# A change to a kernel

A Trainium2 kernel in Tile. Each change is traced through the code before it is run; then its result is given, and at the end why.

## The inputs

From the reference program:

~~~python
kernel_name = 'mk_gnn_resnorm_d2_gnn_r8_e5a633'
~~~

The reference program's inputs, by name, type and shape:

~~~text
x: float32 [6250, 256]
src: int32 [100000]
dst: int32 [100000]
L0_gnn_weight: float32 [512, 256]
L0_gnn_bias: float32 [256]
L1_gnn_W_gc: float32 [256, 256]
L1_gnn_b_gc: float32 [256]
L1_gnn_W_res: float32 [256, 256]
L1_gnn_b_res: float32 [256]
L1_gnn_Wg: float32 [256, 64]
L1_gnn_bg: float32 [64]
L1_gnn_w1: float32 [64, 256, 512]
L1_gnn_b1: float32 [64, 512]
L1_gnn_w2: float32 [64, 512, 256]
L1_gnn_b2: float32 [64, 256]
L1_gnn_gamma: float32 [256]
L1_gnn_beta: float32 [256]
~~~

## The kernel

This version passes the check below.

~~~python
from contextlib import ExitStack
import concourse.bass as bass
import concourse.tile as tile
from concourse import mybir
from concourse.bass import ds
from concourse.masks import make_identity
from concourse._compat import with_exitstack
F32 = mybir.dt.float32
BF16 = mybir.dt.bfloat16
I32 = mybir.dt.int32
AF = mybir.ActivationFunctionType
OP = mybir.AluOpType
AX = mybir.AxisListType
PSUM = bass.MemoryType.PSUM
DRAM = bass.MemoryType.DRAM
P = 128
N = 6250
D = 256
E = 100000
H = 512
NEXP = 64
CAP = 1024
EPS = 1e-5
NT = (N + P - 1) // P
NCH = (E + P - 1) // P
KCH = (NCH + P - 1) // P
ETAIL = E - (NCH - 1) * P
NBLK = (2 * N + NEXP * (P - 1)) // P
NSLOT = NBLK * P
OHB = 8
RB = 7
OUTSIDE = float(1 << 20)
def rows(t):
    return min(P, N - t * P)
@with_exitstack
def gnn_moe_kernel(
    ctx: ExitStack,
    tc: tile.TileContext,
    x,
    src,
    dst,
    L0_gnn_weight,
    L0_gnn_bias,
    L1_gnn_W_gc,
    L1_gnn_b_gc,
    L1_gnn_W_res,
    L1_gnn_b_res,
    L1_gnn_Wg,
    L1_gnn_bg,
    L1_gnn_w1,
    L1_gnn_b1,
    L1_gnn_w2,
    L1_gnn_b2,
    L1_gnn_gamma,
    L1_gnn_beta,
    out,
):
    nc = tc.nc
    def inclusive_sums(pool, start, n, tag):
        cur, step = start, 1
        while step < n:
            nxt = pool.tile([P, n], F32, name=f"{tag}_{step}")
            nc.vector.tensor_copy(nxt[:, :step], cur[:, :step])
            nc.vector.tensor_add(nxt[:, step:], cur[:, step:], cur[:, : n - step])
            cur, step = nxt, 2 * step
        return cur
    def ceil_div_p(pool, res, v, shape, tag):
        i = pool.tile(shape, I32, name=f"{tag}_i")
        nc.vector.tensor_scalar(i, v, float(P - 1), None, op0=OP.add)
        nc.vector.tensor_single_scalar(i, i, 7, op=OP.arith_shift_right)
        nc.vector.tensor_copy(res, i)
    dram = ctx.enter_context(tc.tile_pool(name="dram", bufs=1, space=DRAM))
    const = ctx.enter_context(tc.tile_pool(name="const", bufs=1))
    src_pad = dram.tile([NCH, P], I32, name="src_pad")
    dst_pad = dram.tile([NCH, P], I32, name="dst_pad")
    h_rows = dram.tile([N, D], F32, name="h_rows")
    disp = dram.tile([NSLOT, D], F32, name="disp")
    ffn = dram.tile([NSLOT, D], F32, name="ffn")
    ident = const.tile([P, P], F32, name="ident")
    make_identity(nc, ident)
    iota_p = const.tile([P, 1], F32, name="iota_p")
    nc.gpsimd.iota(iota_p, pattern=[[0, 1]], base=0, channel_multiplier=1,
                   allow_small_or_imprecise_dtypes=True)
    iota_row = const.tile([P, P], F32, name="iota_row")
    nc.gpsimd.iota(iota_row, pattern=[[1, P]], base=0, channel_multiplier=0,
                   allow_small_or_imprecise_dtypes=True)
    eps_col = const.tile([P, 1], F32, name="eps_col")
    nc.vector.memset(eps_col, EPS)
    ones = const.tile([P, P], F32, name="ones")
    nc.vector.memset(ones, 1.0)
    def bcast_row(v, n, tag):
        t = const.tile([P, n], F32, name=tag)
        nc.sync.dma_start(t, bass.AP(tensor=v.tensor, offset=v.offset, ap=[[0, P], [1, n]]))
        return t
    x1_all = const.tile([P, NT, D], F32, name="x1_all")
    xx_all = const.tile([P, NT, D], F32, name="xx_all")
    beta_b = bcast_row(L1_gnn_beta, D, "beta_b")
    gamma_b = bcast_row(L1_gnn_gamma, D, "gamma_b")
    with ExitStack() as gctx:
        gp = gctx.enter_context(tc.tile_pool(name="gp", bufs=1))
        acc = gp.tile([P, NT + 1, D + 1], F32, name="acc")
        acc_f = acc.rearrange("p t d -> p (t d)")
        nc.gpsimd.memset(acc, 0.0)
        hist = gp.tile([P, NT], F32, name="hist")
        nc.vector.memset(hist, 0.0)
        bias0_b = gp.tile([P, D], F32, name="bias0_b")
        bxx_b = gp.tile([P, D], F32, name="bxx_b")
        bxx2 = gp.tile([P, D], F32, name="bxx2")
        for t, v in ((bias0_b, L0_gnn_bias), (bxx_b, L1_gnn_b_gc), (bxx2, L1_gnn_b_res)):
            nc.scalar.dma_start(t, bass.AP(tensor=v.tensor, offset=v.offset, ap=[[0, P], [1, D]]))
        nc.vector.tensor_add(bxx_b, bxx_b, bxx2)
        w0 = gp.tile([P, 4, D], F32, name="w0")
        nc.scalar.dma_start(w0, L0_gnn_weight.rearrange("(k p) n -> p k n", p=P))
        wres = gp.tile([P, 2, D], F32, name="wres")
        nc.scalar.dma_start(wres, L1_gnn_W_res.rearrange("(k p) n -> p k n", p=P))
        wgc = gp.tile([P, 2, D], F32, name="wgc")
        nc.scalar.dma_start(wgc, L1_gnn_W_gc.rearrange("(k p) n -> p k n", p=P))
        cum = gp.tile([P, NT], F32, name="cum")
        dw = gp.tile([P, NT], F32, name="dw")
        wfirst = gp.tile([P, 1], F32, name="wfirst")
        ngrp = gp.tile([1, 1], I32, name="ngrp")
        with tc.tile_pool(name="pl", bufs=1) as pl:
            tail = pl.tile([1, 2, P - ETAIL], I32, name="tail")
            nc.vector.memset(tail[:, 0, :], 0)
            nc.vector.memset(tail[:, 1, :], -1)
            full = (NCH - 1) * P
            for k, (pad, v) in enumerate(((src_pad, src), (dst_pad, dst))):
                nc.sync.dma_start(pad[: NCH - 1, :], v[:full].rearrange("(c e) -> c e", e=P))
                nc.sync.dma_start(pad[NCH - 1 : NCH, :ETAIL], v[full:].rearrange("(c e) -> c e", c=1))
                nc.sync.dma_start(pad[NCH - 1 : NCH, ETAIL:], tail[:, k, :])
            ed = pl.tile([P, KCH, P], I32, name="ed")
            nc.vector.memset(ed[:, KCH - 1, :], -1)
            nfull = (KCH - 1) * P
            nc.sync.dma_start(ed[:, : KCH - 1, :], dst_pad[:nfull, :].rearrange("(k p) e -> p k e", p=P))
            nc.sync.dma_start(ed[: NCH - nfull, KCH - 1, :], dst_pad[nfull:, :])
            mx = pl.tile([P, KCH], F32, name="mx")
            nc.vector.tensor_reduce(mx, ed, AX.X, OP.max)
            neg = pl.tile([P, KCH, P], F32, name="neg")
            nc.vector.tensor_scalar(neg, ed, 0.0, 1e6, op0=OP.is_lt, op1=OP.mult)
            nc.vector.tensor_add(neg, neg, ed)
            mn = pl.tile([P, KCH], F32, name="mn")
            nc.vector.tensor_reduce(mn, neg, AX.X, OP.min)
            first = pl.tile([P, NT], F32, name="first")
            nc.vector.tensor_scalar(first, iota_row[:, :NT], float(P), None, op0=OP.mult)
            beyond = pl.tile([P, NT], F32, name="beyond")
            nc.vector.tensor_scalar(beyond, first, float(P), None, op0=OP.add)
            sh = [P, KCH, NT]
            cond = pl.tile(sh, F32, name="cond")
            nc.vector.tensor_tensor(cond, mn[:, :, None].to_broadcast(sh), beyond[:, None, :].to_broadcast(sh),
                                    op=OP.is_lt)
            cond2 = pl.tile(sh, F32, name="cond2")
            nc.vector.tensor_tensor(cond2, mx[:, :, None].to_broadcast(sh), first[:, None, :].to_broadcast(sh),
                                    op=OP.is_ge)
            nc.vector.tensor_mul(cond, cond, cond2)
            cid = pl.tile([P, 2, KCH], F32, name="cid")
            for k in range(KCH):
                nc.vector.tensor_scalar(cid[:, 0, k : k + 1], iota_p, float(k * P + 1), None, op0=OP.add)
            nc.vector.tensor_scalar(cid[:, 1, :], cid[:, 0, :], -1.0, float(NCH + 1), op0=OP.mult, op1=OP.add)
            ext = pl.tile([P, 2, NT], F32, name="ext")
            for s in range(2):
                nc.vector.tensor_mul(cond2, cond, cid[:, s, :, None].to_broadcast(sh))
                nc.vector.tensor_reduce(ext[:, s, :], cond2.rearrange("p k j -> p j k"), AX.X, OP.max)
            exta = pl.tile([P, 2, NT], F32, name="exta")
            nc.gpsimd.partition_all_reduce(exta.rearrange("p s j -> p (s j)"), ext.rearrange("p s j -> p (s j)"),
                                           P, bass.bass_isa.ReduceOp.max)
            lo = pl.tile([P, NT], F32, name="lo")
            nc.vector.tensor_scalar(lo, exta[:, 1, :], -1.0, float(NCH), op0=OP.mult, op1=OP.add)
            npair = pl.tile([P, NT], F32, name="npair")
            nc.vector.tensor_sub(npair, exta[:, 0, :], lo)
            nc.vector.tensor_scalar_max(npair, npair, 0.0)
            inc = inclusive_sums(pl, npair, NT, "pairs")
            nc.vector.tensor_copy(cum, inc)
            w = pl.tile([P, NT], F32, name="w")
            nc.vector.tensor_sub(w, lo, inc)
            nc.vector.tensor_add(w, w, npair)
            nc.vector.memset(dw, 0.0)
            nc.vector.tensor_sub(dw[:, : NT - 1], w[:, 1:], w[:, : NT - 1])
            nc.vector.tensor_copy(wfirst, w[:, 0:1])
            ceil_div_p(pl, ngrp, inc[0:1, NT - 1 : NT], [1, 1], "ngrp")
        n_groups = nc.values_load(ngrp[0:1, 0:1], min_val=0, max_val=(NT * NCH + P - 1) // P)
        def edge_pass(table, width, count):
            with ExitStack() as c:
                st = c.enter_context(tc.tile_pool(name="st", bufs=1))
                pr = c.enter_context(tc.tile_pool(name="pr", bufs=1))
                ohp = c.enter_context(tc.tile_pool(name="ohp", bufs=3))
                ps = c.enter_context(tc.tile_pool(name="ps", bufs=4, space=PSUM))
                ps1 = c.enter_context(tc.tile_pool(name="ps1", bufs=1, space=PSUM))
                nbuf = 8
                bufs = [st.tile([P, width], F32, name=f"rows{i}") for i in range(nbuf)]
                if width > D:
                    for b in bufs:
                        nc.vector.memset(b[:, D:], 1.0)
                bcol = st.tile([P, 1], F32, name="bcol")
                nc.vector.tensor_copy(bcol, iota_p)
                kinds = [("src", P, I32), ("dst", P, F32), ("til", 1, I32)]
                if count:
                    kinds += [("hi", P, BF16), ("lo", P, BF16)]
                nxt = {k: st.tile([p, P], d, name=f"nxt_{k}") for k, p, d in kinds}
                cur = {k: st.tile([p, P], d, name=f"cur_{k}") for k, p, d in kinds}
                if count:
                    iota_bf = st.tile([P, P], BF16, name="iota_bf")
                    nc.vector.tensor_copy(iota_bf, iota_row)
                def prepare():
                    le = pr.tile([P, NT], F32, name="le")
                    nc.vector.tensor_scalar(le, cum, bcol, None, op0=OP.is_le)
                    jf = pr.tile([P, 1], F32, name="jf")
                    nc.vector.tensor_reduce(jf, le, AX.X, OP.add)
                    nc.vector.tensor_mul(le, le, dw)
                    cf = pr.tile([P, 1], F32, name="cf")
                    nc.vector.tensor_reduce(cf, le, AX.X, OP.add)
                    nc.vector.tensor_scalar(cf, cf, bcol, wfirst, op0=OP.add, op1=OP.add)
                    ci = pr.tile([P, 1], I32, name="ci")
                    nc.vector.tensor_scalar(ci, cf, float(NCH - 1), 0.0, op0=OP.min, op1=OP.max)
                    j128 = pr.tile([P, 1], F32, name="j128")
                    nc.vector.tensor_scalar(j128, jf, float(P), None, op0=OP.mult)
                    nc.vector.tensor_scalar(bcol, bcol, float(P), None, op0=OP.add)
                    sg = pr.tile([P, P], I32, name="sg")
                    dg = pr.tile([P, P], I32, name="dg")
                    for g, pad in ((sg, src_pad), (dg, dst_pad)):
                        nc.gpsimd.indirect_dma_start(
                            out=g, out_offset=None, in_=pad,
                            in_offset=bass.IndirectOffsetOnAxis(ap=ci[:, 0:1], axis=0))
                    sf = pr.tile([P, P], F32, name="sf")
                    nc.scalar.copy(sf, sg)
                    dl = pr.tile([P, P], F32, name="dl")
                    nc.vector.tensor_scalar(dl, dg, j128, None, op0=OP.subtract)
                    pt = ps1.tile([P, 3, P], F32, name="pt")
                    nc.tensor.transpose(pt[:, 0, :], sf, ident)
                    nc.tensor.transpose(pt[:, 1, :], dl, ident)
                    nc.tensor.transpose(pt[:1, 2, :], jf, ident)
                    nc.vector.tensor_copy(nxt["src"], pt[:, 0, :])
                    nc.vector.tensor_copy(nxt["dst"], pt[:, 1, :])
                    nc.vector.tensor_copy(nxt["til"], pt[:1, 2, :])
                    if count:
                        ok = pr.tile([P, P], F32, name="ok")
                        nc.vector.tensor_scalar(ok, nxt["dst"], 0.0, None, op0=OP.is_ge)
                        nc.vector.scalar_tensor_tensor(ok, nxt["dst"], float(P), ok, op0=OP.is_lt, op1=OP.mult)
                        hi = pr.tile([P, P], I32, name="hi")
                        nc.vector.tensor_single_scalar(hi, nxt["src"], 7, op=OP.arith_shift_right)
                        lw = pr.tile([P, P], I32, name="lw")
                        nc.vector.tensor_single_scalar(lw, nxt["src"], P - 1, op=OP.bitwise_and)
                        nc.vector.scalar_tensor_tensor(ok, hi, 1.0, ok, op0=OP.add, op1=OP.mult)
                        nc.vector.tensor_scalar(nxt["hi"], ok, -1.0, None, op0=OP.add)
                        nc.vector.tensor_copy(nxt["lo"], lw)
                prepare()
                with tc.For_i(0, n_groups, 1):
                    for k, _, _ in kinds:
                        nc.vector.tensor_copy(cur[k], nxt[k])
                    prepare()
                    if count:
                        ph = ps1.tile([P, NT], F32, name="ph")
                    for k in range(P):
                        if k % OHB == 0:
                            sh = [P, OHB, P]
                            col = slice(k, k + OHB)
                            oh = ohp.tile(sh, F32, name="oh")
                            nc.vector.tensor_tensor(
                                oh, iota_row[:, None, :].to_broadcast(sh),
                                cur["dst"][:, col, None].to_broadcast(sh), op=OP.is_equal)
                            if count:
                                ohl = ohp.tile(sh, BF16, name="ohl")
                                nc.vector.tensor_tensor(
                                    ohl, iota_bf[:, None, :].to_broadcast(sh),
                                    cur["lo"][:, col, None].to_broadcast(sh), op=OP.is_equal)
                                sh2 = [P, OHB, NT]
                                ohh = ohp.tile(sh2, BF16, name="ohh")
                                nc.vector.tensor_tensor(
                                    ohh, iota_bf[:, None, :NT].to_broadcast(sh2),
                                    cur["hi"][:, col, None].to_broadcast(sh2), op=OP.is_equal)
                        r = bufs[k % nbuf]
                        nc.gpsimd.indirect_dma_start(
                            out=r[:, :D], out_offset=None, in_=table,
                            in_offset=bass.IndirectOffsetOnAxis(ap=cur["src"][:, k : k + 1], axis=0))
                        p = ps.tile([P, width], F32, name="p")
                        nc.tensor.matmul(p, oh[:, k % OHB, :], r, start=True, stop=True)
                        if count:
                            nc.tensor.matmul(ph, ohl[:, k % OHB, :], ohh[:, k % OHB, :],
                                             start=(k == 0), stop=(k == P - 1))
                        j = nc.vector.value_load(cur["til"][0:1, k : k + 1], min_val=0, max_val=NT)
                        a = acc_f[:, ds(j * (D + 1), width)]
                        nc.vector.tensor_add(a, a, p)
                    if count:
                        nc.vector.tensor_add(hist, hist, ph)
        edge_pass(x, D + 1, True)
        rdeg = gp.tile([P, NT], F32, name="rdeg")
        rsq_in = gp.tile([P, NT], F32, name="rsq_in")
        rsq_out = gp.tile([P, NT], F32, name="rsq_out")
        nc.vector.tensor_scalar_max(rdeg, acc[:, :NT, D], 1.0)
        nc.scalar.activation(rsq_in, rdeg, AF.Sqrt)
        nc.vector.reciprocal(rsq_in, rsq_in)
        nc.vector.reciprocal(rdeg, rdeg)
        nc.vector.tensor_scalar_max(rsq_out, hist, 1.0)
        nc.scalar.activation(rsq_out, rsq_out, AF.Sqrt)
        nc.vector.reciprocal(rsq_out, rsq_out)
        with ExitStack() as c:
            zp = c.enter_context(tc.tile_pool(name="zp", bufs=1))
            wk = c.enter_context(tc.tile_pool(name="wk", bufs=3))
            ps = c.enter_context(tc.tile_pool(name="psc", bufs=2, space=PSUM))
            zero = zp.tile([P, D], F32, name="zero")
            nc.vector.memset(zero, 0.0)
            dv = disp.rearrange("(p r) d -> p r d", p=P)
            step = 23
            for r0 in range(0, NBLK, step):
                r1 = min(r0 + step, NBLK)
                nc.sync.dma_start(dv[:, r0:r1, :], zero[:, None, :].to_broadcast([P, r1 - r0, D]))
            for t in range(NT):
                n = rows(t)
                xt = wk.tile([P, D], F32, name="xt")
                nc.scalar.dma_start(xt[:n], x[t * P : t * P + n, :])
                agg = wk.tile([P, D], F32, name="agg")
                nc.scalar.activation(agg[:n], acc[:n, t, :D], AF.Copy, scale=rdeg[:n, t : t + 1])
                xb = wk.tile([P, D], F32, name="xb")
                nc.gpsimd.tensor_add(xb[:n], xt[:n], bias0_b[:n])
                pt = ps.tile([P, 4, P], F32, name="pt")
                for k in range(4):
                    s = (xt, agg)[k // 2]
                    nc.tensor.transpose(pt[:, k, :n], s[:n, (k % 2) * P : (k % 2 + 1) * P], ident[:n, :n])
                tt = wk.tile([P, 4, P], F32, name="tt")
                nc.vector.tensor_copy(tt[:, :, :n], pt[:, :, :n])
                po = ps.tile([P, D], F32, name="po")
                for k in range(4):
                    nc.tensor.matmul(po[:n], tt[:, k, :n], w0[:, k, :], start=(k == 0), stop=(k == 3))
                sq = wk.tile([P, D], F32, name="sq")
                ss = wk.tile([P, 1], F32, name="ss")
                nc.scalar.activation(sq[:n], po[:n], AF.Square, accum_out=ss[:n])
                nc.scalar.activation(ss[:n], ss[:n], AF.Sqrt)
                rn = wk.tile([P, 1], F32, name="rn")
                nc.vector.reciprocal(rn[:n], ss[:n])
                z = wk.tile([P, D], F32, name="z")
                nc.vector.scalar_tensor_tensor(z[:n], po[:n], rn[:n], xb[:n], op0=OP.mult, op1=OP.add)
                bn = wk.tile([P, 6], F32, name="bn")
                nc.vector.bn_stats(bn[:n], z[:n])
                mv = wk.tile([P, 2], F32, name="mv")
                nc.vector.bn_aggr(mv[:n], bn[:n])
                sd = wk.tile([P, 1], F32, name="sd")
                nc.scalar.activation(sd[:n], mv[:n, 1:2], AF.Sqrt, bias=eps_col[:n])
                nc.vector.reciprocal(sd[:n], sd[:n])
                x1 = x1_all[:, t, :]
                nc.vector.tensor_scalar(x1[:n], z[:n], mv[:n, 0:1], sd[:n], op0=OP.subtract, op1=OP.mult)
                hh = wk.tile([P, D], F32, name="hh")
                nc.scalar.activation(hh[:n], x1[:n], AF.Copy, scale=rsq_out[:n, t : t + 1])
                nc.sync.dma_start(h_rows[t * P : t * P + n, :], hh[:n])
                nc.gpsimd.memset(acc[:, t, :], 0.0)
                pt2 = ps.tile([P, 2, P], F32, name="pt2")
                for k in range(2):
                    nc.tensor.transpose(pt2[:, k, :n], x1[:n, k * P : (k + 1) * P], ident[:n, :n])
                t2 = wk.tile([P, 2, P], F32, name="t2")
                nc.scalar.copy(t2[:, :, :n], pt2[:, :, :n])
                pr = ps.tile([P, D], F32, name="pr")
                for k in range(2):
                    nc.tensor.matmul(pr[:n], t2[:, k, :n], wres[:, k, :], start=(k == 0), stop=(k == 1))
                nc.vector.tensor_add(xx_all[:n, t, :], pr[:n], bxx_b[:n])
        edge_pass(h_rows, D, False)
        with ExitStack() as c:
            wk = c.enter_context(tc.tile_pool(name="wke", bufs=3))
            ps = c.enter_context(tc.tile_pool(name="pse", bufs=3, space=PSUM))
            for t in range(NT):
                n = rows(t)
                m = wk.tile([P, D], F32, name="m")
                nc.scalar.activation(m[:n], acc[:n, t, :D], AF.Copy, scale=rsq_in[:n, t : t + 1])
                pt = ps.tile([P, 2, P], F32, name="pt")
                for k in range(2):
                    nc.tensor.transpose(pt[:, k, :n], m[:n, k * P : (k + 1) * P], ident[:n, :n])
                mt = wk.tile([P, 2, P], F32, name="mt")
                nc.scalar.copy(mt[:, :, :n], pt[:, :, :n])
                pg = ps.tile([P, D], F32, name="pg")
                for k in range(2):
                    nc.tensor.matmul(pg[:n], mt[:, k, :n], wgc[:, k, :], start=(k == 0), stop=(k == 1))
                nc.vector.tensor_add(xx_all[:n, t, :], xx_all[:n, t, :], pg[:n])
    route = ctx.enter_context(tc.tile_pool(name="route", bufs=1))
    sel1 = route.tile([P, NT, NEXP], BF16, name="sel1")
    sel2 = route.tile([P, NT, NEXP], BF16, name="sel2")
    gate1 = route.tile([P, NT], F32, name="gate1")
    gate2 = route.tile([P, NT], F32, name="gate2")
    put1 = route.tile([P, NT], I32, name="put1")
    put2 = route.tile([P, NT], I32, name="put2")
    get1 = route.tile([P, NT], I32, name="get1")
    get2 = route.tile([P, NT], I32, name="get2")
    blk_exp = route.tile([1, 2 * P], I32, name="blk_exp")
    b1c = route.tile([P, 4, NBLK], F32, name="b1c")
    b2s = route.tile([NEXP, D], F32, name="b2s")
    nc.scalar.dma_start(b2s, L1_gnn_b2)
    with ExitStack() as c:
        rp = c.enter_context(tc.tile_pool(name="rp", bufs=1))
        wk = c.enter_context(tc.tile_pool(name="wkr", bufs=3))
        ps = c.enter_context(tc.tile_pool(name="psr", bufs=2, space=PSUM))
        wg = rp.tile([P, 2, NEXP], F32, name="wg")
        nc.sync.dma_start(wg, L1_gnn_Wg.rearrange("(k p) n -> p k n", p=P))
        bg_b = rp.tile([P, NEXP], F32, name="bg_b")
        nc.sync.dma_start(bg_b, bass.AP(tensor=L1_gnn_bg.tensor, offset=L1_gnn_bg.offset, ap=[[0, P], [1, NEXP]]))
        b1s = rp.tile([NEXP, H], F32, name="b1s")
        nc.sync.dma_start(b1s, L1_gnn_b1)
        lg = rp.tile([P, NT, NEXP], F32, name="lg")
        nc.vector.memset(lg[:, NT - 1, :], 0.0)
        for t in range(NT):
            n = rows(t)
            pt = ps.tile([P, 2, P], F32, name="pt")
            for k in range(2):
                nc.tensor.transpose(pt[:, k, :n], xx_all[:n, t, k * P : (k + 1) * P], ident[:n, :n])
            xt = wk.tile([P, 2, P], F32, name="xt")
            nc.scalar.copy(xt[:, :, :n], pt[:, :, :n])
            pl = ps.tile([P, NEXP], F32, name="pl")
            for k in range(2):
                nc.tensor.matmul(pl[:n], xt[:, k, :n], wg[:, k, :], start=(k == 0), stop=(k == 1))
            nc.vector.tensor_add(lg[:n, t, :], pl[:n], bg_b[:n])
        sh = [P, NT, NEXP]
        enum = rp.tile([P, NEXP], F32, name="enum")
        nc.vector.tensor_scalar(enum, iota_row[:, :NEXP], float(-NEXP), None, op0=OP.add)
        live = rp.tile([P, 1], F32, name="live")
        nc.vector.tensor_scalar(live, iota_p, float(rows(NT - 1)), None, op0=OP.is_lt)
        tmp = rp.tile(sh, F32, name="tmp")
        top = rp.tile([P, 2, NT], F32, name="top")
        at = rp.tile([P, NT], F32, name="at")
        for s, sel in enumerate((sel1, sel2)):
            nc.vector.tensor_reduce(top[:, s, :], lg, AX.X, OP.max)
            nc.vector.tensor_tensor(tmp, lg, top[:, s, :, None].to_broadcast(sh), op=OP.is_equal)
            nc.vector.tensor_mul(tmp, tmp, enum[:, None, :].to_broadcast(sh))
            nc.vector.tensor_reduce(at, tmp, AX.X, OP.min)
            nc.vector.tensor_tensor(sel, enum[:, None, :].to_broadcast(sh), at[:, :, None].to_broadcast(sh),
                                    op=OP.is_equal)
            if s == 0:
                nc.vector.scalar_tensor_tensor(lg, sel, -1e30, lg, op0=OP.mult, op1=OP.add)
        for sel in (sel1, sel2):
            nc.vector.tensor_scalar(sel[:, NT - 1, :], sel[:, NT - 1, :], live, None, op0=OP.mult)
        both = rp.tile(sh, BF16, name="both")
        nc.vector.tensor_add(both, sel1, sel2)
        ex = rp.tile([P, NT], F32, name="ex")
        nc.vector.tensor_sub(ex, top[:, 1, :], top[:, 0, :])
        nc.scalar.activation(ex, ex, AF.Exp)
        nc.vector.tensor_scalar(gate1, ex, 1.0, None, op0=OP.add)
        nc.vector.reciprocal(gate1, gate1)
        nc.vector.tensor_mul(gate2, gate1, ex)
        upper = rp.tile([P, P], BF16, name="upper")
        nc.vector.tensor_scalar(upper, iota_row, iota_p, None, op0=OP.is_gt)
        ones_bf = rp.tile([P, P], BF16, name="ones_bf")
        nc.vector.memset(ones_bf, 1.0)
        rank = rp.tile(sh, F32, name="rank")
        base = rp.tile([P, NT + 1, NEXP], F32, name="base")
        nc.vector.memset(base[:, 0, :], 0.0)
        for t0 in range(0, NT, RB):
            blk = slice(t0, t0 + RB)
            pb = ps.tile([P, RB, NEXP], F32, name="pb")
            nc.tensor.matmul(pb, upper, both[:, blk, :], start=True, stop=True)
            ptot = ps.tile([P, RB, NEXP], F32, name="ptot")
            nc.tensor.matmul(ptot, ones_bf, both[:, blk, :], start=True, stop=True)
            for t in range(RB):
                nc.vector.tensor_add(base[:, t0 + t + 1, :], base[:, t0 + t, :], ptot[:, t, :])
            nc.vector.tensor_add(rank[:, blk, :], pb, base[:, blk, :])
        kept = rp.tile([P, NEXP], F32, name="kept")
        nc.vector.tensor_scalar_min(kept, base[:, NT, :], float(CAP))
        nblk = rp.tile([P, NEXP], F32, name="nblk")
        ceil_div_p(rp, nblk, kept, [P, NEXP], "nblk")
        upto = inclusive_sums(rp, nblk, NEXP, "blks")
        begin = rp.tile([P, NEXP], F32, name="begin")
        nc.vector.tensor_sub(begin, upto, nblk)
        nc.vector.tensor_scalar(begin, begin, float(P), None, op0=OP.mult)
        nc.vector.tensor_scalar(tmp, rank, float(CAP), OUTSIDE, op0=OP.is_ge, op1=OP.mult)
        nc.vector.tensor_add(rank, rank, tmp)
        nc.vector.tensor_add(rank, rank, begin[:, None, :].to_broadcast(sh))
        slot = rp.tile([P, NT], F32, name="slot")
        fits = rp.tile([P, NT], F32, name="fits")
        for sel, gate, put, get in ((sel1, gate1, put1, get1), (sel2, gate2, put2, get2)):
            nc.vector.tensor_mul(tmp, rank, sel)
            nc.vector.tensor_reduce(slot, tmp, AX.X, OP.add)
            nc.vector.tensor_copy(put, slot)
            nc.vector.tensor_scalar(get, slot, float(NSLOT - 1), None, op0=OP.min)
            nc.vector.tensor_scalar(fits, slot, float(NSLOT), None, op0=OP.is_lt)
            nc.vector.tensor_mul(gate, gate, fits)
        puts = []
        for t in range(NT):
            n = rows(t)
            for put in (put1, put2):
                i = nc.gpsimd.indirect_dma_start(
                    out=disp, out_offset=bass.IndirectOffsetOnAxis(ap=put[:n, t : t + 1], axis=0),
                    in_=xx_all[:n, t, :], in_offset=None, bounds_check=NSLOT - 1, oob_is_err=False)
                for o in puts:
                    tc.declare_no_dep(i.ins, o.ins, reason="each token of each expert has a row of its own")
                puts.append(i)
        ebt = rp.tile([NEXP, 2 * P], F32, name="ebt")
        for half in range(2):
            bc = wk.tile([P, 1], F32, name="bc")
            nc.vector.tensor_scalar(bc, iota_p, float(half * P), None, op0=OP.add)
            le = wk.tile([P, NEXP], F32, name="le")
            nc.vector.tensor_scalar(le, upto, bc, None, op0=OP.is_le)
            eb = wk.tile([P, 1], F32, name="eb")
            nc.vector.tensor_reduce(eb, le, AX.X, OP.add)
            nc.vector.tensor_scalar_min(eb, eb, float(NEXP - 1))
            pe = ps.tile([P, 2, P], F32, name="pt")
            nc.tensor.transpose(pe[:1, 0, :], eb, ident)
            nc.vector.tensor_copy(blk_exp[:, half * P : (half + 1) * P], pe[:1, 0, :])
            nc.vector.tensor_scalar(le, iota_row[:, :NEXP], eb, None, op0=OP.is_equal)
            nc.tensor.transpose(pe[:NEXP, 1, :], le, ident)
            nc.vector.tensor_copy(ebt[:, half * P : (half + 1) * P], pe[:NEXP, 1, :])
        b1v = b1s.rearrange("e (m c) -> e c m", c=4)
        for hc in range(4):
            pb1 = ps.tile([P, NBLK], F32, name="pb")
            nc.tensor.matmul(pb1, b1v[:, hc, :], ebt[:, :NBLK], start=True, stop=True)
            nc.vector.tensor_copy(b1c[:, hc, :], pb1)
    with ExitStack() as c:
        wp = c.enter_context(tc.tile_pool(name="wp", bufs=4))
        wk = c.enter_context(tc.tile_pool(name="wkm", bufs=3))
        ps = c.enter_context(tc.tile_pool(name="psm", bufs=2, space=PSUM))
        c.enter_context(tc.manual_schedule(engines={mybir.EngineType.SP}))
        w1v = L1_gnn_w1.rearrange("e (p k) h -> e p (k h)", p=P)
        w2v = L1_gnn_w2.rearrange("e (p k) d -> e p (k d)", p=P)
        for b in range(NBLK):
            e = nc.sync.value_load(blk_exp[0:1, b : b + 1], min_val=0, max_val=NEXP - 1)
            w1t = wp.tile([P, 2 * H], F32, name="w1t")
            nc.sync.dma_start(w1t, w1v[ds(e, 1)].rearrange("o p f -> (o p) f"))
            w2t = wp.tile([P, 4 * D], F32, name="w2t")
            nc.sync.dma_start(w2t, w2v[ds(e, 1)].rearrange("o p f -> (o p) f"))
            xb = wk.tile([P, D], F32, name="xb")
            nc.scalar.dma_start(xb, disp[b * P : (b + 1) * P, :])
            xv = xb.rearrange("p (m c) -> p c m", c=2)
            pt = ps.tile([P, 2, P], F32, name="pt")
            for k in range(2):
                nc.tensor.transpose(pt[:, k, :], xv[:, k, :], ident)
            xt = wk.tile([P, 2, P], F32, name="xt")
            nc.vector.tensor_copy(xt, pt)
            w1m = w1t.rearrange("p (k m c) -> p k c m", k=2, c=4)
            ph = ps.tile([P, 4, P], F32, name="ph")
            for hc in range(4):
                for k in range(2):
                    nc.tensor.matmul(ph[:, hc, :], w1m[:, k, hc, :], xt[:, k, :], start=(k == 0), stop=(k == 1))
            h1 = wk.tile([P, 4, P], F32, name="h1")
            for hc in range(4):
                nc.scalar.activation(h1[:, hc, :], ph[:, hc, :], AF.Gelu, bias=b1c[:, hc, b : b + 1])
            po = ps.tile([P, D], F32, name="po")
            for hc in range(4):
                nc.tensor.matmul(po, h1[:, hc, :], w2t[:, hc * D : (hc + 1) * D], start=(hc == 0), stop=(hc == 3))
            ob = wk.tile([P, D], F32, name="ob")
            nc.vector.tensor_copy(ob, po)
            nc.gpsimd.dma_start(ffn[b * P : (b + 1) * P, :], ob)
    with ExitStack() as c:
        fp = c.enter_context(tc.tile_pool(name="fp", bufs=1))
        wk = c.enter_context(tc.tile_pool(name="wkf", bufs=4))
        ps = c.enter_context(tc.tile_pool(name="psf", bufs=2, space=PSUM))
        pacc = c.enter_context(tc.tile_pool(name="pacc", bufs=1, space=PSUM))
        total = pacc.tile([P, D], F32, name="total")
        for t in range(NT):
            n = rows(t)
            y = []
            for s, get in enumerate((get1, get2)):
                ys = wk.tile([P, D], F32, name=f"y{s}")
                nc.gpsimd.indirect_dma_start(
                    out=ys[:n], out_offset=None, in_=ffn,
                    in_offset=bass.IndirectOffsetOnAxis(ap=get[:n, t : t + 1], axis=0))
                y.append(ys)
            g = wk.tile([P, NEXP], F32, name="g")
            nc.vector.tensor_scalar(g[:n], sel1[:n, t, :], gate1[:n, t : t + 1], None, op0=OP.mult)
            nc.vector.scalar_tensor_tensor(g[:n], sel2[:n, t, :], gate2[:n, t : t + 1], g[:n],
                                           op0=OP.mult, op1=OP.add)
            pg = ps.tile([NEXP, P], F32, name="pg")
            nc.tensor.transpose(pg[:, :n], g[:n], ident[:n, :n])
            gt = wk.tile([NEXP, P], F32, name="gt")
            nc.scalar.copy(gt[:, :n], pg[:, :n])
            pb = ps.tile([P, D], F32, name="pb")
            nc.tensor.matmul(pb[:n], gt[:, :n], b2s, start=True, stop=True)
            yt = xx_all[:n, t, :]
            nc.vector.tensor_add(yt, yt, pb[:n])
            for ys, gate in zip(y, (gate1, gate2)):
                nc.vector.scalar_tensor_tensor(yt, ys[:n], gate[:n, t : t + 1], yt, op0=OP.mult, op1=OP.add)
            nc.tensor.matmul(total, ones[:n], yt, start=(t == 0), stop=(t == NT - 1))
        mean = fp.tile([P, D], F32, name="mean")
        nc.vector.tensor_scalar(mean, total, 1.0 / N, None, op0=OP.mult)
        spread = pacc.tile([P, D], F32, name="spread")
        for t in range(NT):
            n = rows(t)
            yt = xx_all[:n, t, :]
            nc.vector.tensor_sub(yt, yt, mean[:n])
            sq = wk.tile([P, D], F32, name="sq")
            nc.scalar.activation(sq[:n], yt, AF.Square)
            nc.tensor.matmul(spread, ones[:n], sq[:n], start=(t == 0), stop=(t == NT - 1))
            nc.gpsimd.tensor_add(x1_all[:n, t, :], x1_all[:n, t, :], beta_b[:n])
        gain = fp.tile([P, D], F32, name="gain")
        nc.scalar.activation(gain, spread, AF.Sqrt, bias=eps_col, scale=1.0 / N)
        nc.vector.reciprocal(gain, gain)
        nc.vector.tensor_mul(gain, gain, gamma_b)
        for t in range(NT):
            n = rows(t)
            z = wk.tile([P, D], F32, name="z")
            nc.vector.tensor_mul(z[:n], xx_all[:n, t, :], gain[:n])
            nc.vector.tensor_add(z[:n], z[:n], x1_all[:n, t, :])
            bn = wk.tile([P, 6], F32, name="bn")
            nc.vector.bn_stats(bn[:n], z[:n])
            mv = wk.tile([P, 2], F32, name="mv")
            nc.vector.bn_aggr(mv[:n], bn[:n])
            sd = wk.tile([P, 1], F32, name="sd")
            nc.scalar.activation(sd[:n], mv[:n, 1:2], AF.Sqrt, bias=eps_col[:n])
            nc.vector.reciprocal(sd[:n], sd[:n])
            nb = wk.tile([P, 1], F32, name="nb")
            nc.vector.scalar_tensor_tensor(nb[:n], mv[:n, 0:1], -1.0, sd[:n], op0=OP.mult, op1=OP.mult)
            o = wk.tile([P, D], F32, name="o")
            nc.scalar.activation(o[:n], z[:n], AF.Identity, bias=nb[:n], scale=sd[:n])
            nc.sync.dma_start(out[t * P : t * P + n, :], o[:n])
_INS = ["x", "src", "dst", "L0_gnn_weight", "L0_gnn_bias", "L1_gnn_W_gc", "L1_gnn_b_gc", "L1_gnn_W_res",
        "L1_gnn_b_res", "L1_gnn_Wg", "L1_gnn_bg", "L1_gnn_w1", "L1_gnn_b1", "L1_gnn_w2", "L1_gnn_b2",
        "L1_gnn_gamma", "L1_gnn_beta"]
_OUTS = [((N, D), "float32")]
def kernel(**inputs):
    import numpy as _np
    import concourse.bacc as _bacc
    import concourse.tile as _tile
    from concourse import mybir as _mybir
    from concourse.bass_utils import run_bass_kernel_spmd as _run
    nc = _bacc.Bacc("TRN2", target_bir_lowering=False, num_devices=1)
    arrays, args = {}, []
    for name in _INS:
        a = _np.ascontiguousarray(inputs[name])
        arrays[f"in_{name}_dram"] = a
        args.append(nc.dram_tensor(f"in_{name}_dram", a.shape, _mybir.dt.from_np(a.dtype), kind="ExternalInput").ap())
    for i, (shape, dtype) in enumerate(_OUTS):
        dt = _mybir.dt.from_np(_np.dtype(dtype))
        args.append(nc.dram_tensor(f"out_{i}_dram", shape, dt, kind="ExternalOutput").ap())
    with _tile.TileContext(nc) as tc:
        gnn_moe_kernel(tc, *args)
    r = _run(nc, [arrays], core_ids=[0])
    got = tuple(r.results[0][f"out_{i}_dram"] for i in range(len(_OUTS)))
    return got[0]
~~~

## The check

Each version is built for the chip and then run in the instruction-level simulator with its race detector on. The run must end, and the outputs must be finite and agree with the reference within bounds. A version can fail by a data race, a semaphore race, a deadlock, NaN or inf, wrong values, a read of memory that it has not written, or a refusal by the build. The simulator fills memory that was never written with NaN and refuses most reads of bytes that still belong to an earlier tile. Tile gives a tile its slot at its first write; tiles of one tag take their slots in the order in which the code first writes them, while other ready work may be reordered; a deadlock over slots is found when the kernel is built.

## Change 1, to the kernel above

~~~diff
--- before.py
+++ after.py
@@ -25,8 +25,12 @@
 NCH = (E + P - 1) // P
 KCH = (NCH + P - 1) // P
 ETAIL = E - (NCH - 1) * P
-NBLK = (2 * N + NEXP * (P - 1)) // P
-NSLOT = NBLK * P
+WROWS = 2 * P
+NWIDE = NEXP + (2 * N - NEXP * (P + 1)) // WROWS
+NARROW0 = NWIDE * WROWS
+NSLOT = NARROW0 + NEXP * P
+WSTATIC = 28
+NSTATIC = 44
 OHB = 8
 RB = 7
 OUTSIDE = float(1 << 20)
@@ -281,6 +285,14 @@
                         nc.vector.tensor_add(a, a, p)
                     if count:
                         nc.vector.tensor_add(hist, hist, ph)
+        zero = gp.tile([P, D], F32, name="zero")
+        nc.vector.memset(zero, 0.0)
+        for v in (disp, ffn):
+            dv = v.rearrange("(p r) d -> p r d", p=P)
+            step = 28
+            for r0 in range(0, NSLOT // P, step):
+                r1 = min(r0 + step, NSLOT // P)
+                nc.sync.dma_start(dv[:, r0:r1, :], zero[:, None, :].to_broadcast([P, r1 - r0, D]))
         edge_pass(x, D + 1, True)
         rdeg = gp.tile([P, NT], F32, name="rdeg")
         rsq_in = gp.tile([P, NT], F32, name="rsq_in")
@@ -293,16 +305,8 @@
         nc.scalar.activation(rsq_out, rsq_out, AF.Sqrt)
         nc.vector.reciprocal(rsq_out, rsq_out)
         with ExitStack() as c:
-            zp = c.enter_context(tc.tile_pool(name="zp", bufs=1))
             wk = c.enter_context(tc.tile_pool(name="wk", bufs=3))
             ps = c.enter_context(tc.tile_pool(name="psc", bufs=2, space=PSUM))
-            zero = zp.tile([P, D], F32, name="zero")
-            nc.vector.memset(zero, 0.0)
-            dv = disp.rearrange("(p r) d -> p r d", p=P)
-            step = 23
-            for r0 in range(0, NBLK, step):
-                r1 = min(r0 + step, NBLK)
-                nc.sync.dma_start(dv[:, r0:r1, :], zero[:, None, :].to_broadcast([P, r1 - r0, D]))
             for t in range(NT):
                 n = rows(t)
                 xt = wk.tile([P, D], F32, name="xt")
@@ -376,8 +380,9 @@
     put2 = route.tile([P, NT], I32, name="put2")
     get1 = route.tile([P, NT], I32, name="get1")
     get2 = route.tile([P, NT], I32, name="get2")
-    blk_exp = route.tile([1, 2 * P], I32, name="blk_exp")
-    b1c = route.tile([P, 4, NBLK], F32, name="b1c")
+    unit_exp = route.tile([1, 2, P], I32, name="unit_exp")
+    b1c = route.tile([P, 2, 4, P], F32, name="b1c")
+    more = route.tile([1, 2], I32, name="more")
     b2s = route.tile([NEXP, D], F32, name="b2s")
     nc.scalar.dma_start(b2s, L1_gnn_b2)
     with ExitStack() as c:
@@ -450,13 +455,33 @@
         nc.vector.tensor_scalar_min(kept, base[:, NT, :], float(CAP))
         nblk = rp.tile([P, NEXP], F32, name="nblk")
         ceil_div_p(rp, nblk, kept, [P, NEXP], "nblk")
-        upto = inclusive_sums(rp, nblk, NEXP, "blks")
+        units = rp.tile([P, 2, NEXP], F32, name="units")
+        half = rp.tile([P, NEXP], I32, name="half")
+        nc.vector.tensor_copy(half, nblk)
+        nc.vector.tensor_single_scalar(half, half, 1, op=OP.arith_shift_right)
+        nc.vector.tensor_copy(units[:, 0, :], half)
+        nc.vector.scalar_tensor_tensor(units[:, 1, :], units[:, 0, :], -2.0, nblk, op0=OP.mult, op1=OP.add)
+        upto = [inclusive_sums(rp, units[:, k, :], NEXP, f"upto{k}") for k in range(2)]
         begin = rp.tile([P, NEXP], F32, name="begin")
-        nc.vector.tensor_sub(begin, upto, nblk)
-        nc.vector.tensor_scalar(begin, begin, float(P), None, op0=OP.mult)
-        nc.vector.tensor_scalar(tmp, rank, float(CAP), OUTSIDE, op0=OP.is_ge, op1=OP.mult)
+        nc.vector.tensor_sub(begin, upto[0], units[:, 0, :])
+        nc.vector.tensor_scalar(begin, begin, float(WROWS), None, op0=OP.mult)
+        wrows = rp.tile([P, NEXP], F32, name="wrows")
+        nc.vector.tensor_scalar(wrows, units[:, 0, :], float(WROWS), None, op0=OP.mult)
+        move = rp.tile([P, NEXP], F32, name="move")
+        nc.vector.tensor_sub(move, upto[1], units[:, 1, :])
+        nc.vector.tensor_scalar(move, move, float(P), float(NARROW0), op0=OP.mult, op1=OP.add)
+        nc.vector.tensor_sub(move, move, wrows)
+        nc.vector.tensor_sub(move, move, begin)
+        for k, done in enumerate((WSTATIC, NSTATIC)):
+            nc.vector.tensor_scalar(more[:, k : k + 1], upto[k][0:1, NEXP - 1 : NEXP], float(-done), 0.0,
+                                    op0=OP.add, op1=OP.max)
+        nc.vector.tensor_tensor(tmp, rank, wrows[:, None, :].to_broadcast(sh), op=OP.is_ge)
+        nc.vector.tensor_mul(tmp, tmp, move[:, None, :].to_broadcast(sh))
+        full = rp.tile(sh, F32, name="full")
+        nc.vector.tensor_scalar(full, rank, float(CAP), OUTSIDE, op0=OP.is_ge, op1=OP.mult)
+        nc.vector.tensor_add(rank, rank, begin[:, None, :].to_broadcast(sh))
         nc.vector.tensor_add(rank, rank, tmp)
-        nc.vector.tensor_add(rank, rank, begin[:, None, :].to_broadcast(sh))
+        nc.vector.tensor_add(rank, rank, full)
         slot = rp.tile([P, NT], F32, name="slot")
         fits = rp.tile([P, NT], F32, name="fits")
         for sel, gate, put, get in ((sel1, gate1, put1, get1), (sel2, gate2, put2, get2)):
@@ -476,61 +501,90 @@
                 for o in puts:
                     tc.declare_no_dep(i.ins, o.ins, reason="each token of each expert has a row of its own")
                 puts.append(i)
-        ebt = rp.tile([NEXP, 2 * P], F32, name="ebt")
-        for half in range(2):
-            bc = wk.tile([P, 1], F32, name="bc")
-            nc.vector.tensor_scalar(bc, iota_p, float(half * P), None, op0=OP.add)
+        b1v = b1s.rearrange("e (m c) -> e c m", c=4)
+        for k in range(2):
             le = wk.tile([P, NEXP], F32, name="le")
-            nc.vector.tensor_scalar(le, upto, bc, None, op0=OP.is_le)
+            nc.vector.tensor_scalar(le, upto[k], iota_p, None, op0=OP.is_le)
             eb = wk.tile([P, 1], F32, name="eb")
             nc.vector.tensor_reduce(eb, le, AX.X, OP.add)
             nc.vector.tensor_scalar_min(eb, eb, float(NEXP - 1))
             pe = ps.tile([P, 2, P], F32, name="pt")
             nc.tensor.transpose(pe[:1, 0, :], eb, ident)
-            nc.vector.tensor_copy(blk_exp[:, half * P : (half + 1) * P], pe[:1, 0, :])
+            nc.vector.tensor_copy(unit_exp[:, k, :], pe[:1, 0, :])
             nc.vector.tensor_scalar(le, iota_row[:, :NEXP], eb, None, op0=OP.is_equal)
             nc.tensor.transpose(pe[:NEXP, 1, :], le, ident)
-            nc.vector.tensor_copy(ebt[:, half * P : (half + 1) * P], pe[:NEXP, 1, :])
-        b1v = b1s.rearrange("e (m c) -> e c m", c=4)
+            ebt = wk.tile([NEXP, P], F32, name="ebt")
+            nc.vector.tensor_copy(ebt, pe[:NEXP, 1, :])
+            pb1 = ps.tile([P, 4, P], F32, name="pb")
+            for hc in range(4):
+                nc.tensor.matmul(pb1[:, hc, :], b1v[:, hc, :], ebt, start=True, stop=True)
+            nc.vector.tensor_copy(b1c[:, k, :, :], pb1)
+    n_more = [nc.values_load(more[0:1, k : k + 1], min_val=0, max_val=m)
+              for k, m in enumerate((NWIDE - WSTATIC, NEXP - NSTATIC))]
+    w1v = L1_gnn_w1.rearrange("e (p k) h -> e p (k h)", p=P)
+    w2v = L1_gnn_w2.rearrange("e (p k) d -> e p (k d)", p=P)
+    def unit(k, wp, wk, ps, e, row, bias):
+        nh = 2 - k
+        w1t = wp.tile([P, 2 * H], F32, name="w1t")
+        nc.sync.dma_start(w1t, w1v[ds(e, 1)].rearrange("o p f -> (o p) f"))
+        w2t = wp.tile([P, 4 * D], F32, name="w2t")
+        nc.sync.dma_start(w2t, w2v[ds(e, 1)].rearrange("o p f -> (o p) f"))
+        xb = wk.tile([P, nh, D], F32, name=f"xb{k}")
+        nc.scalar.dma_start(xb, disp[ds(row, nh * P), :].rearrange("(h p) d -> p h d", p=P))
+        pt = ps.tile([P, 2, 2, P], F32, name="pt")
+        xv = xb.rearrange("p h (m c) -> p h c m", c=2)
+        for h in range(nh):
+            for c in range(2):
+                nc.tensor.transpose(pt[:, c, h, :], xv[:, h, c, :], ident)
+        xt = wk.tile([P, 2, nh, P], F32, name=f"xt{k}")
+        nc.vector.tensor_copy(xt, pt[:, :, :nh, :])
+        ph = ps.tile([P, 4, 2, P], F32, name="ph")
+        h1 = wk.tile([P, 4, nh, P], F32, name=f"h1{k}")
+        if k == 0:
+            w1m = w1t.rearrange("p (k m c) -> p k c m", k=2, c=4)
+            for hc in range(4):
+                for c in range(2):
+                    nc.tensor.matmul(ph[:, hc], w1m[:, c, hc, :], xt[:, c], start=(c == 0), stop=(c == 1))
+            pre = [ph[:, hc] for hc in range(4)]
+        else:
+            phf = ph.rearrange("p c h m -> p (c h m)")
+            for c in range(2):
+                nc.tensor.matmul(phf[:, :H], xt[:, c, 0, :], w1t[:, c * H : (c + 1) * H],
+                                 start=(c == 0), stop=(c == 1))
+            hr = wk.tile([P, H], F32, name="hr")
+            nc.vector.tensor_copy(hr, phf[:, :H])
+            hv = hr.rearrange("p (m c) -> p c m", c=4)
+            pre = [phf[:, H + hc * P : H + (hc + 1) * P] for hc in range(4)]
+            for hc in range(4):
+                nc.tensor.transpose(pre[hc], hv[:, hc, :], ident)
         for hc in range(4):
-            pb1 = ps.tile([P, NBLK], F32, name="pb")
-            nc.tensor.matmul(pb1, b1v[:, hc, :], ebt[:, :NBLK], start=True, stop=True)
-            nc.vector.tensor_copy(b1c[:, hc, :], pb1)
+            nc.scalar.activation(h1[:, hc].rearrange("p h m -> p (h m)"),
+                                 pre[hc].rearrange("p h m -> p (h m)") if k == 0 else pre[hc],
+                                 AF.Gelu, bias=bias(hc))
+        ob = wk.tile([P, nh, D], F32, name=f"ob{k}")
+        for h in range(nh):
+            po = ps.tile([P, D], F32, name="po")
+            for hc in range(4):
+                nc.tensor.matmul(po, h1[:, hc, h, :], w2t[:, hc * D : (hc + 1) * D], start=(hc == 0), stop=(hc == 3))
+            nc.vector.tensor_copy(ob[:, h, :], po)
+        nc.gpsimd.dma_start(ffn[ds(row, nh * P), :].rearrange("(h p) d -> p h d", p=P), ob)
     with ExitStack() as c:
         wp = c.enter_context(tc.tile_pool(name="wp", bufs=4))
         wk = c.enter_context(tc.tile_pool(name="wkm", bufs=3))
         ps = c.enter_context(tc.tile_pool(name="psm", bufs=2, space=PSUM))
-        c.enter_context(tc.manual_schedule(engines={mybir.EngineType.SP}))
-        w1v = L1_gnn_w1.rearrange("e (p k) h -> e p (k h)", p=P)
-        w2v = L1_gnn_w2.rearrange("e (p k) d -> e p (k d)", p=P)
-        for b in range(NBLK):
-            e = nc.sync.value_load(blk_exp[0:1, b : b + 1], min_val=0, max_val=NEXP - 1)
-            w1t = wp.tile([P, 2 * H], F32, name="w1t")
-            nc.sync.dma_start(w1t, w1v[ds(e, 1)].rearrange("o p f -> (o p) f"))
-            w2t = wp.tile([P, 4 * D], F32, name="w2t")
-            nc.sync.dma_start(w2t, w2v[ds(e, 1)].rearrange("o p f -> (o p) f"))
-            xb = wk.tile([P, D], F32, name="xb")
-            nc.scalar.dma_start(xb, disp[b * P : (b + 1) * P, :])
-            xv = xb.rearrange("p (m c) -> p c m", c=2)
-            pt = ps.tile([P, 2, P], F32, name="pt")
-            for k in range(2):
-                nc.tensor.transpose(pt[:, k, :], xv[:, k, :], ident)
-            xt = wk.tile([P, 2, P], F32, name="xt")
-            nc.vector.tensor_copy(xt, pt)
-            w1m = w1t.rearrange("p (k m c) -> p k c m", k=2, c=4)
-            ph = ps.tile([P, 4, P], F32, name="ph")
-            for hc in range(4):
-                for k in range(2):
-                    nc.tensor.matmul(ph[:, hc, :], w1m[:, k, hc, :], xt[:, k, :], start=(k == 0), stop=(k == 1))
-            h1 = wk.tile([P, 4, P], F32, name="h1")
-            for hc in range(4):
-                nc.scalar.activation(h1[:, hc, :], ph[:, hc, :], AF.Gelu, bias=b1c[:, hc, b : b + 1])
-            po = ps.tile([P, D], F32, name="po")
-            for hc in range(4):
-                nc.tensor.matmul(po, h1[:, hc, :], w2t[:, hc * D : (hc + 1) * D], start=(hc == 0), stop=(hc == 3))
-            ob = wk.tile([P, D], F32, name="ob")
-            nc.vector.tensor_copy(ob, po)
-            nc.gpsimd.dma_start(ffn[b * P : (b + 1) * P, :], ob)
+        with tc.manual_schedule(engines={mybir.EngineType.SP}):
+            for k, done in enumerate((WSTATIC, NSTATIC)):
+                for u in range(done):
+                    e = nc.sync.value_load(unit_exp[0:1, k, u : u + 1], min_val=0, max_val=NEXP - 1)
+                    unit(k, wp, wk, ps, e, u * WROWS if k == 0 else NARROW0 + u * P,
+                         lambda hc, k=k, u=u: b1c[:, k, hc, u : u + 1])
+        for k, done in enumerate((WSTATIC, NSTATIC)):
+            with tc.For_i(0, n_more[k], 1) as i:
+                e = nc.sync.value_load(unit_exp[0:1, k, ds(i + done, 1)], min_val=0, max_val=NEXP - 1)
+                bu = wk.tile([P, 4], F32, name="bu")
+                nc.vector.tensor_copy(bu, b1c[:, k, :, ds(i + done, 1)].rearrange("p c o -> p (c o)"))
+                row = (i + done) * WROWS if k == 0 else (i + done) * P + NARROW0
+                unit(k, wp, wk, ps, e, row, lambda hc: bu[:, hc : hc + 1])
     with ExitStack() as c:
         fp = c.enter_context(tc.tile_pool(name="fp", bufs=1))
         wk = c.enter_context(tc.tile_pool(name="wkf", bufs=4))
~~~

### Trace

1. The diff, in order.
 - Constants: `NBLK` goes. NWIDE = 64 + (12500 - 8256)//256 = 80, NARROW0 = 20480, NSLOT = 28672 (224 × 128).
 - `zero` moves to `gp`. Zeroing now covers `disp` and `ffn`, before the first `edge_pass`.
 - `unit_exp` [1,2,128], `b1c` [P,2,4,128] and `more` [1,2] join `route`.
 - Routing splits each expert's blocks into wide pairs and at most one narrow block; `units`, `half`, `wrows`, `move` and `full` are new in `rp`.
 - Expert lookup runs per kind; tag `pb` is now [P,4,P] and `ebt` is in `wk`.
 - `values_load` of `more`; `unit()`; 28 + 44 static units; two `For_i` loops.

2. Is NWIDE large enough? An expert with w wide units has ceil(c/128) ≥ 2w, so c ≥ 256w - 127. Summed over 64 experts, w ≤ (12500 + 8128)/256 = 80.6, which gives 80. Narrow units number at most 64. So `more` is at most 80 - 28 = 52 and 64 - 44 = 20, matching `max_val`. The `max` with 0.0 covers fewer units than the static count.

3. Slot arithmetic. An expert with 300 kept tokens has nblk 3, wide 1, narrow 1 and wrows 256. Rank 255 gives begin + 255. For rank 256 the mask `is_ge` is 1, and begin + 256 + move = 256 - 256 + 20480 + 128·index, the first row of its narrow block. For nblk 2, rank stays below 256. A rank ≥ 1024 gets `full` = 2^20; with any move it is above 28672, so the put is dropped and `fits` is 0. Both `tmp` and `full` are formed from `rank` before the three adds modify it. All numbers stay below 2^24, exact in fp32.

4. Uninitialised DRAM? Zero DMAs run r0 = 0, 28, ..., 196, and 224/28 = 8 with no tail, over both tensors. A dropped token reads `ffn` row 28671 with gate 0; that row is zero or computed, so finite. Partly filled units read zero rows of `disp`. `zero` is written by the `memset` above. The puts declare independence only from one another, so the tracked order after the zero writes remains; the unit writes to `ffn` follow its zero writes by the same tracking.

5. Expert lookup. `le` counts experts with `upto[k]` ≤ u, which is the owner of unit u. Unused units get 64, clamped to 63. `unit_exp[:, k, :]` is fully written for both k, as is `b1c[:, k, :, :]`, before `n_more` and the units read them. `pb1` is 2048 B, one bank; its four matmuls are each a complete group on disjoint columns, so clearing of bits hurts none.

6. PSUM. Stage `psr`: pt, pl, pb, ptot at 2 each = 8 banks. Stage `psm`: pt 2048 B (1), ph 4096 B (2), po 1024 B padded (1); 4 × 2 = 8 banks. Exactly full.

7. SBUF at routing, in bytes with small tiles padded to 32. `const`: 50176·2 + 512·3 + 1024·2 + 64 = 104000. `route`: 12544 + 1344 + 1024 + 4096 + 32 + 1024 = 20064. `rp`: lg, tmp, rank, full 50176; base 12800; both 6272; b1s 2048; wg and units 1024; twelve sums 3072; small ones (sixteen-odd tiles) about 4160; total about 79552. `wkr`: 3·(1024 + 256 + 32 + 512) = 5472. Sum 209088. The Trainium skill's SBUF page leaves about 208 KiB, 212992, after the descriptor scratch. It fits by about 3.9 KB.

8. SBUF in the unit stage: `wp` 4·8192 = 32768. `wkm` per buffer: xb 2048 + 1024, xt 2048 + 1024, h1 4096 + 2048, hr 2048, ob 2048 + 1024, bu 32 = 17440, times 3 = 52320. With 124064 below: 209152. It fits by about 3.7 KB. `rp` has closed by then, and `gp` closed earlier.

9. Wide unit, u = 0. `xb` holds rows p and 128 + p. Four transposes fill `pt`; `xt` copies all of it. `ph[:, hc]` is 256 columns: hc 0,1 in the first bank, hc 2,3 in the second, so no matmul crosses a bank. Each hc runs its c = 0 and c = 1 consecutively, so a later start in that bank clears bits only after the group finished. D index is 2m + c on both `xv` and `w1m`; H index is 4m + hc in `w1m`, `b1v` and `w2v`. u = 27 ends at row 7168, inside the wide area.

10. Narrow unit. Only `pt[:, c, 0, :]` is written, and the copy reads `pt[:, :, :1, :]`, so no unwritten PSUM is read. `phf[:, :H]` is exactly the first bank: lhsT `xt[:, c, 0, :]`, 512 moving columns. `hr` copies it, `hv` takes 4m + c, and transposes fill columns 512..1023, the second bank. The activation reads those only. Layout [m, token] equals the wide one, and `b1c` bias is per partition m.

11. Do engines collide in a bank? ScalarE reads hc 0 while TensorE may write hc 1 in the same bank; the Tile dependency tracking serializes same-bank accesses of two engines. VectorE reads `hr` from the first bank while transposes go to the second. No GpSimd operand is in PSUM; the `ob` DMA is from SBUF.

12. Slots and SP order: within `manual_schedule`, SP issues value load, w1t, w2t per unit, in unit order; w1t of unit 4 waits on unit 0's matmuls, which need only earlier loads and the scalar-queue `xb`. No wait points backwards. Two `po` tiles per wide unit cycle through two slots, each freed by its copy into `ob`.

13. Dynamic loops. Wide i = 0: unit 28, row 7168. Last i = 51: unit 79, row 20224, ends 20480. Narrow last i = 19: unit 63, row 28544, ends 28672, exactly NSLOT. The bias goes through `bu`, copied at a register offset on VectorE, and `e` is loaded on SP, where the weight DMAs use it; `row` comes from the loop index. The rearrangement `"p c o -> p (c o)"` merges a size-1 last axis into a strided c; the last address pattern is [128, 4], expressible. How the builder bounds i, or treats that size-1 axis, is not shown. A zero trip count leaves nothing unwritten that is read later.

14. Leftovers: no `NBLK`, `blk_exp` or old `zp` reference remains. The `for c` inside `unit` is local to it and leaves the ExitStack `c` alone.

15. Weighing: no certain fault is found. The riskiest new access is the narrow loop's `disp[ds(row, nh * P), :]`, closed by `max_val` of `NEXP - NSTATIC`, which ends it at row 28672; the tightest resources, 8 PSUM banks and about 3.7 KB of SBUF left, both fit. Residual risk is a build refusal in the dynamic slices. The forecast is a pass.

Verdict before the run: it passes the check (chance of passing: 77 in 100).

### Result

The version passed the check. It also gave the right result on a Trainium2 chip.

## Why change 1 passed

A near version produced NaN or inf:

~~~text
NonfiniteError: ffn_64 has 4352 nan elements, 13.28125% of the runs that the gather moves
~~~

From that version to this one:

~~~diff
--- before.py
+++ after.py
@@ -26,6 +26,6 @@
 KCH = (NCH + P - 1) // P
 ETAIL = E - (NCH - 1) * P
-NWIDE = (2 * N) // (P + 1) // 2 + 1
 WROWS = 2 * P
+NWIDE = NEXP + (2 * N - NEXP * (P + 1)) // WROWS
 NARROW0 = NWIDE * WROWS
 NSLOT = NARROW0 + NEXP * P
@@ -286,4 +286,12 @@
                     if count:
                         nc.vector.tensor_add(hist, hist, ph)
+        zero = gp.tile([P, D], F32, name="zero")
+        nc.vector.memset(zero, 0.0)
+        for v in (disp, ffn):
+            dv = v.rearrange("(p r) d -> p r d", p=P)
+            step = 28
+            for r0 in range(0, NSLOT // P, step):
+                r1 = min(r0 + step, NSLOT // P)
+                nc.sync.dma_start(dv[:, r0:r1, :], zero[:, None, :].to_broadcast([P, r1 - r0, D]))
         edge_pass(x, D + 1, True)
         rdeg = gp.tile([P, NT], F32, name="rdeg")
@@ -298,14 +306,6 @@
         nc.vector.reciprocal(rsq_out, rsq_out)
         with ExitStack() as c:
-            zp = c.enter_context(tc.tile_pool(name="zp", bufs=1))
             wk = c.enter_context(tc.tile_pool(name="wk", bufs=3))
             ps = c.enter_context(tc.tile_pool(name="psc", bufs=2, space=PSUM))
-            zero = zp.tile([P, D], F32, name="zero")
-            nc.vector.memset(zero, 0.0)
-            dv = disp.rearrange("(p r) d -> p r d", p=P)
-            step = 22
-            for r0 in range(0, NSLOT // P, step):
-                r1 = min(r0 + step, NSLOT // P)
-                nc.sync.dma_start(dv[:, r0:r1, :], zero[:, None, :].to_broadcast([P, r1 - r0, D]))
             for t in range(NT):
                 n = rows(t)
~~~

The easiest place to break is the `ffn` row read for a dropped token. A pick with rank at least `CAP` gets `OUTSIDE` added, so `get` is clamped to `NSLOT - 1`, here row 28671. That row belongs to narrow unit 63, which is computed only if all 64 experts have a narrow unit. The kernel before the change ran all 161 blocks, so its last row, 20607, was always written. The change runs 28 wide and 44 narrow units plus the counted rest, and nothing else would write that row.

`for v in (disp, ffn):` zeroes it first. `fits` sets the gate to 0, but 0 × NaN is still NaN, so the row itself must be finite.

The near version zeroed only `disp`. Its message fits: 4352 / 256 = 17 rows, and 17 of 128 gathered rows is 13.28125%. Likely these are 17 dropped picks of one token tile, all sent to its last row, 20735; the message names no rows. The rule that unwritten memory holds NaN is the checker's.

The `NWIDE` edit (49 to 80) is not needed to explain the NaN: as long as the loop runs every counted unit, too few wide units would make wide rows overlap narrow ones, not leave them unwritten. Its effect alone was not run.

The trace in hindsight. The forecast was right. No step that the verdict rests on is false; step 5 has one slip, since `n_more` reads `more`, not `unit_exp` or `b1c`. Step 4 decided it: it followed a dropped token to row 28671 and closed it by the zeroing of `ffn`, the line the near version lacked. Recounting gives its 224/28 = 8 DMAs per tensor, step 2's 80, step 6's eight banks twice, and 209088 and 209152 bytes in steps 7 and 8. Step 13 left open how the builder bounds `i` and the size-1 axis; the pass settles that the build accepts them. It does not show that either dynamic loop reached its last trip.

To carry over. When a change computes only the used blocks of a DRAM buffer instead of all of them, check who writes the clamped row that masked gathers still read, because a gate of 0 does not remove NaN.
